# Convolution, Mamba scans, axis-wise selective scans and dynamic filtering on images

A Trainium2 kernel in raw Bass, and a series of changes to it. Each change is traced through the code, then its result is given.

The kernel runs as phases that pass data through DRAM tensors and an SBUF image `acc`; the printed changes concern `phase_axis`. There each tile of 512 tokens is processed as 96 units in six groups of 16, and one engine block each for vector, scalar, gpsimd and tensor walks the same unit numbers. For a unit, the tensor engine spreads rows into two-bank `pb` and `pc`, the scalar engine fills `rv` and `av`, the vector engine forms a product, updates `rv` and scans in `bv`, gpsimd multiplies `rv` by `bv`, and the tensor engine adds the result into `py`. Between units the vector, scalar and tensor engines prepare the next tile through one shared PSUM buffer `pf`, handed over with `s_ff` (filled) and `s_fe` (free). Ordering between engines comes from explicit semaphore waits, so each engine's own issue order decides what can be waiting behind what.

## The inputs

The reference program's inputs, by name, type and shape:

~~~text
x: float32 [4, 64, 64, 64]
L0_conv_dwh_w: float32 [64, 1, 3, 1]
L0_conv_dwh_b: float32 [64]
L0_conv_dww_w: float32 [64, 1, 1, 3]
L0_conv_dww_b: float32 [64]
L0_conv_conv_w: float32 [64, 64, 1, 1]
L0_conv_conv_b: float32 [64]
L0_conv_bn_g: float32 [64]
L0_conv_bn_b: float32 [64]
L0_conv_bn_m: float32 [64]
L0_conv_bn_v: float32 [64]
L0_conv_ln_g: float32 [64]
L0_conv_ln_b: float32 [64]
L0_conv_in_proj_w: float32 [256, 64]
L0_conv_convd_w: float32 [128, 1, 4]
L0_conv_convd_b: float32 [128]
L0_conv_x_proj_w: float32 [36, 128]
L0_conv_dt_proj_w: float32 [128, 4]
L0_conv_dt_proj_b: float32 [128]
L0_conv_A_log: float32 [128, 16]
L0_conv_Dp: float32 [128]
L0_conv_out_proj_w: float32 [64, 128]
L1_conv_hd_w: float32 [96, 64]
L1_conv_hm_in_w: float32 [384, 96]
L1_conv_hm_conv_w: float32 [192, 1, 4]
L1_conv_hm_conv_b: float32 [192]
L1_conv_hm_xproj_w: float32 [198, 192]
L1_conv_hm_dproj_w: float32 [192, 6]
L1_conv_hm_dproj_b: float32 [192]
L1_conv_hm_A_log: float32 [192, 96]
L1_conv_hm_D: float32 [192]
L1_conv_hm_out_w: float32 [96, 192]
L1_conv_hu_w: float32 [64, 96]
L1_conv_hn_gamma: float32 [64]
L1_conv_hn_beta: float32 [64]
L1_conv_hn_mean: float32 [64]
L1_conv_hn_var: float32 [64]
L1_conv_wd_w: float32 [96, 64]
L1_conv_wm_in_w: float32 [384, 96]
L1_conv_wm_conv_w: float32 [192, 1, 4]
L1_conv_wm_conv_b: float32 [192]
L1_conv_wm_xproj_w: float32 [198, 192]
L1_conv_wm_dproj_w: float32 [192, 6]
L1_conv_wm_dproj_b: float32 [192]
L1_conv_wm_A_log: float32 [192, 96]
L1_conv_wm_D: float32 [192]
L1_conv_wm_out_w: float32 [96, 192]
L1_conv_wu_w: float32 [64, 96]
L1_conv_wn_gamma: float32 [64]
L1_conv_wn_beta: float32 [64]
L1_conv_wn_mean: float32 [64]
L1_conv_wn_var: float32 [64]
L2_conv_w1: float32 [32, 64, 3, 3]
L2_conv_b1: float32 [32]
L2_conv_w2: float32 [9, 32, 1, 1]
L2_conv_b2: float32 [9]
L3_conv_in_proj_w: float32 [256, 64]
L3_conv_conv_w: float32 [128, 4]
L3_conv_conv_b: float32 [128]
L3_conv_x_proj_w: float32 [36, 128]
L3_conv_dt_proj_w: float32 [128, 4]
L3_conv_dt_proj_b: float32 [128]
L3_conv_A_log: float32 [128, 16]
L3_conv_D: float32 [128]
L3_conv_out_proj_w: float32 [64, 128]
L3_conv_proj_w: float32 [64, 64]
L3_conv_proj_b: float32 [64]
L3_conv_ln_g: float32 [64]
L3_conv_ln_b: float32 [64]
~~~

## The kernel

This version passes the check below. Parts that the changes do not touch are left out, as marked.

~~~python
from contextlib import ExitStack
import numpy as np
import concourse.bass as bass
from concourse import mybir
F32 = mybir.dt.float32
BF16 = mybir.dt.bfloat16
ALU = mybir.AluOpType
ACT = mybir.ActivationFunctionType
AX_X = mybir.AxisListType.X
B, C, H, W = 4, 64, 64, 64
L = H * W
NT = B * L
TOK = 512
ROWS = TOK // W
TPB = L // TOK
TILES = NT // TOK
HT = TILES // 2
HIST = 3
SLOT = HIST + TOK
PADR = 2 * H + 3
PADW = W + 2
D = 128
NS = 16
RANK = 4
DX = 192
NX = 96
RX = 6
EX = 96
JB = DX // 64
G16 = NX // 16
SEQ = 64
NSEQ = TOK // SEQ
RESET = 1.0e5
HALF_LOG = 0.5 * float(np.log(1.0e6))
def image_row(b2, rb):
    return b2 * (H + 1) + rb * ROWS
def phase_conv_norm(nc, sem, ident_in, w, x, seq_s, hn_s):
    with ExitStack() as ctx:
        def sb(name, shape):
            return ctx.enter_context(nc.sbuf_tensor("a_" + name, shape, F32))
        def ps(name, shape):
            return ctx.enter_context(nc.psum_tensor("a_" + name, shape, F32))
# ... lines 43 to 66 left out
        DWH_B, DWW_B, CONV_B, BN_G, BN_B, BN_M, BN_V, LN_G, LN_B, TH, TW = 0, 1, 2, 3, 4, 5, 6, 7, 8, 9, 12
# ... lines 68 to 73 left out
        PREP = 12
        with nc.Block() as block:
            @block.sync
            def _(sp):
# ... lines 78 to 90 left out
                with sp.Fori(0, 2) as b2:
                    with sp.Fori(0, TPB) as rb:
# ... lines 93 to 99 left out
                        for g in range(2):
                            sp.dma_start(hn_s[:, bass.ds(b2 * TPB + rb + g * HT, 1), HIST:SLOT],
                                         hn[g * C:(g + 1) * C, :].unsqueeze(1)).then_inc(s_out, 16)
                        for g in range(2):
                            sp.dma_start(hn_s[:, bass.ds(b2 * TPB + rb + g * HT + 1, 1), 0:HIST],
                                         hn[g * C:(g + 1) * C, TOK - HIST:TOK].unsqueeze(1)).then_inc(s_out, 16)
                sp.wait_ge(s_out, 16 * (B + 6 * HT))
                for t in range(0, TILES, TPB):
# ... lines 108 to 112 left out
                def step(ins):
                    k[0] += 1
                    ins.then_inc(s_dve, 1)
                    dve.wait_ge(s_dve, k[0])
# ... lines 117 to 155 left out
            def _(act):
# ... lines 157 to 163 left out
                with act.Fori(0, HT) as i:
                    act.wait_ge(s_conv, i + 1)
                    act.wait_ge(s_out, i * 96 + 16 * B)
                    a.activation(seq[:], pc[:], ACT.Relu, bias=shift[:], scale=scale[:]).then_inc(s_seq, 1)
                    act.wait_ge(s_mean, i + 1)
                    a.activation(sq[:], pm[:], ACT.Square).then_inc(s_sq, 1)
# ... lines 170 to 174 left out
            def _(pe):
                t = nc.tensor
                pe.wait_ge(s_dve, 7)
                t.matmul(pb[:, 0:1], plain[:], sumb[:], start=True, stop=True).then_inc(s_bias, 1)
                pe.wait_ge(s_img, 16 * B)
                with pe.Fori(0, 2) as b2:
# ... lines 181 to 192 left out
def phase_mamba(nc, sem, ident_in, tag, w, u_s, res_s, out_s, reset, final):
    with ExitStack() as ctx:
        def sb(name, shape, dtype=F32):
            return ctx.enter_context(nc.sbuf_tensor(tag + name, shape, dtype))
        def ps(name, shape):
            return ctx.enter_context(nc.psum_tensor(tag + name, shape, F32))
        GV, LAG = 8, 4
        UB = 4
# ... lines 201 to 203 left out
        CB, DTB, DP, AL = 0, 1, 2, 3
# ... lines 205 to 267 left out
        NW = 10 + (3 if final else 0)
        def tiles(eng):
            yield 0, 0, False, True
            with eng.Fori(0, TILES // 2 - 1) as m:
                for k in (1, 2):
                    yield m * 2 + k, k % 2, True, True
            yield TILES - 1, 1, True, False
        with nc.Block() as block:
# ... lines 276 to 287 left out
                def load_input(i, p):
                    sync.dma_start(u[0:C, p:p + 1, :], u_s[:, bass.ds(i, 1), :]).then_inc(s_u[p], 16)
                    sync.dma_start(u[C:128, p:p + 1, 0:SLOT - 1], u_s[:, bass.ds(i, 1), 1:SLOT]).then_inc(s_u[p], 16)
                def load_residual(i, p):
                    sync.dma_start(res[:, p, :], res_s[:, bass.ds(i * TOK, TOK)]).then_inc(s_res[p], 16)
                def store(i):
                    sync.dma_start(out_s[:, bass.ds(i * TOK, TOK)], ot[:]).then_inc(s_out, 16)
# ... lines 295 to 310 left out
            def _(dve):
                v = nc.vector
                k = [0]
                def step(ins):
                    k[0] += 1
                    ins.then_inc(s_prep, 1)
                    dve.wait_ge(s_prep, k[0])
# ... lines 318 to 350 left out
                def silu(T):
                    dve.wait_ge(s_tanh, 2 * T + 1)
                    v.tensor_scalar(v0[:], pf[:], cbh[:, 0:1], None, ALU.add).then_inc(s_v, 1)
                    dve.wait_ge(s_v, T + 1)
                    v.scalar_tensor_tensor(xc[:], th[:], 1.0, v0[:], ALU.add, ALU.mult).then_inc(s_xc, 1)
                def gates(T, tp):
                    dve.wait_ge(s_tanh, 2 * T + 2)
                    v.scalar_tensor_tensor(gate[:, tp], tg[:], 1.0, pg[:], ALU.add, ALU.mult).then_inc(s_gate, 1)
                def remainder(T, tp):
                    dve.wait_ge(s_hi, T + 1)
                    v.tensor_tensor(rest[:], pf[:], bc[:, tp], ALU.subtract).then_inc(s_rest, 1)
                def low(T, tp):
                    dve.wait_ge(s_mid, T + 1)
                    v.tensor_tensor(bc[32:64, tp], rest[32:64], bc[32:64, tp], ALU.subtract).then_inc(s_bc, 1)
                def steps(T, tp):
                    dve.wait_ge(s_sp, T + 1)
                    v.tensor_tensor(dt[:, tp], dt[:, tp], sp[:], ALU.add).then_inc(s_dt, 1)
                    dve.wait_ge(s_dt, T + 1)
                    v.tensor_tensor(dx[:, tp], dt[:, tp], xc[:], ALU.mult).then_inc(s_dx, 1)
                def gated(T, tp):
                    dve.wait_ge(s_y, (T + 1) * NS + GV)
                    v.tensor_tensor(yz[:], py[:, tp], gate[:, tp], ALU.mult).then_inc(s_yz, 1)
                def residual_ready(T, tp):
                    dve.wait_ge(s_res[tp], T * 8 + (16 if tp == 0 else 8))
                def out_plain(T, tp):
                    dve.wait_ge(s_o, T + 1)
                    dve.wait_ge(s_out, 16 * T + 16)
                    residual_ready(T, tp)
                    v.tensor_tensor(ot[:], py[0:C, tp], res[:, tp], ALU.add).then_inc(s_done, 1)
                def norm(T):
                    dve.wait_ge(s_rs, T + 1)
                    v.tensor_tensor(n3[:], n1[:], n2[:], ALU.mult).then_inc(s_pn, 1)
                    dve.wait_ge(s_pn, 3 * T + 1)
                    v.tensor_scalar(n1[:], n3[:], half[:, 1:2], half[:, 2:3], ALU.mult, ALU.add).then_inc(s_pn, 1)
# ... lines 385 to 391 left out
                def product(i, p, n):
                    un = i * NS + n
                    dve.wait_ge(s_bb, un + 1)
                    dve.wait_ge(s_h, un + 1)
                    v.tensor_tensor(bv[:, n % UB, :], pb[:, n % 2, :], dx[:, p], ALU.mult).then_inc(s_b, 1)
                def scan(i, n):
                    un = i * NS + n
                    dve.wait_ge(s_b, un + 3)
                    dve.wait_ge(s_a, un + 1)
                    v.tensor_tensor_scan(hs[:, n, :], av[:, n % UB, :], bv[:, n % UB, :], st[:, n:n + 1],
                                         ALU.mult, ALU.add).then_inc(s_h, 1)
                silu(0)
                gates(0, 0)
# ... lines 405 to 407 left out
                for i, p, before, behind in tiles(dve):
# ... lines 409 to 429 left out
                    scan(i, NS - 1)
                    dve.wait_ge(s_h, i * NS + NS + UB)
                    v.tensor_scalar(st[:], hs[:, :, TOK - 1], keep[:, bass.ds(i, 1)], None, ALU.mult).then_inc(s_st, 1)
                    dve.wait_ge(s_st, i + 1)
# ... lines 434 to 442 left out
            def _(act):
# ... lines 444 to 447 left out
                def tanhs(T):
                    act.wait_ge(s_xz, T + 1)
                    a.activation(th[:], pf[:], ACT.Tanh, bias=cbh[:, 0:1]).then_inc(s_tanh, 1)
                    a.activation(tg[:], pg[:], ACT.Tanh).then_inc(s_tanh, 1)
                def high(T, tp):
                    act.wait_ge(s_rows, T + 1)
                    a.activation(bc[:, tp], pf[:], ACT.Copy).then_inc(s_hi, 1)
                def softplus(T, tp):
                    act.wait_ge(s_dtp, T + 1)
                    a.activation(sp[:], pg[:], ACT.Abs, bias=cols[:, DTB:DTB + 1]).then_inc(s_act, 1)
                    a.activation(dt[:, tp], pg[:], ACT.Relu, bias=cols[:, DTB:DTB + 1])
                    act.wait_ge(s_act, 2 * T + 1)
                    a.activation(sp[:], sp[:], ACT.Exp, scale=-1.0).then_inc(s_act, 1)
                def middle(T, tp):
                    act.wait_ge(s_rest, T + 1)
                    a.activation(bc[0:64, tp], rest[0:64], ACT.Copy).then_inc(s_mid, 1)
                def log(T):
                    act.wait_ge(s_act, 2 * T + 2)
                    a.activation(sp[:], sp[:], ACT.Ln, bias=1.0).then_inc(s_sp, 1)
                def squares(T, tp):
                    act.wait_ge(s_o, T + 1)
                    a.activation(n1[:], py[0:C, tp], ACT.Identity, bias=half[:, 0:1])
                    a.activation(n2[:], py[0:C, tp], ACT.Square, bias=half[:, 0:1]).then_inc(s_sq, 1)
                def rsqrt(T, tp):
                    act.wait_ge(s_var, T + 1)
                    a.activation(n2[:], py[0:C, tp], ACT.Ln, bias=eps[0:C, :]).then_inc(s_sq, 1)
                    act.wait_ge(s_sq, 2 * T + 2)
                    a.activation(n2[:], n2[:], ACT.Exp, scale=-0.5).then_inc(s_rs, 1)
                def tanh_out(T):
                    act.wait_ge(s_pn, 3 * T + 2)
                    a.activation(n2[:], n1[:], ACT.Tanh).then_inc(s_tn, 1)
# ... lines 479 to 483 left out
                for i, p, before, behind in tiles(act):
                    act.wait_ge(s_dt, i + 1)
                    for n in range(NS):
                        un = i * NS + n
                        act.wait_ge(s_h, un + 1)
                        a.activation(av[:, n % UB, :], dt[:, p], ACT.Exp, scale=amat[:, n:n + 1]).then_inc(s_a, 1)
                        act.wait_ge(s_cb, un + 1)
                        act.wait_ge(s_g, un + 1)
                        a.activation(cv[:, n % UB, :], pc[:, n % 2, :], ACT.Copy).then_inc(s_c, 1)
                        if before and n == 6 and final:
                            squares(i - 1, 1 - p)
# ... lines 495 to 512 left out
            @block.gpsimd
            def _(pool):
                g = nc.gpsimd
                for i, p, before, behind in tiles(pool):
                    for n in range(NS):
                        un = i * NS + n
                        pool.wait_ge(s_h, un + 1 + UB)
                        pool.wait_ge(s_c, un + 3)
                        pool.wait_ge(s_y, un + 1)
                        g.tensor_tensor(gv[:, n % GV, :], hs[:, n, :], cv[:, n % UB, :], ALU.mult).then_inc(s_g, 1)
            @block.tensor
            def _(pe):
# ... lines 525 to 527 left out
                if final:
# ... lines 529 to 531 left out
                    pe.wait_ge(s_wps, 4)
                    t.matmul(pb[:, 0, 0:C], opw[:], pjc[:], start=True, stop=True).then_inc(s_wps, 1)
                pe.wait_ge(s_ready, 1)
                def in_proj(T, tp, first):
                    pe.wait_ge(s_u[tp], T * 16 + (32 if tp == 0 else 16))
                    if not first:
                        pe.wait_ge(s_rest, T)
                    for m in range(2):
                        t.matmul(pf[:], tapw[:, m, :], u[:, tp, 2 * m:2 * m + TOK], start=(m == 0), stop=(m == 1))
                def gate_proj(T, tp, first):
                    if not first:
                        pe.wait_ge(s_act, 2 * T)
                    t.matmul(pg[:], gatew[:], u[0:C, tp, HIST:SLOT], start=True, stop=True).then_inc(s_xz, 1)
                def x_proj(T):
                    pe.wait_ge(s_xc, T + 1)
                    t.matmul(pf[:], wbc[:].rearrange("p a n -> p (a n)"), xc[:], start=True, stop=True).then_inc(s_rows, 1)
                def dt_proj(T):
                    pe.wait_ge(s_gate, T + 1)
                    t.matmul(pg[:], wdt[:], xc[:], start=True, stop=True).then_inc(s_dtp, 1)
                def out_proj(T, tp):
                    pe.wait_ge(s_yz, T + 1)
                    t.matmul(py[0:C, tp], outT[:], yz[:], start=True, stop=True).then_inc(s_o, 1)
                def variance(T, tp):
                    pe.wait_ge(s_sq, 2 * T + 1)
                    t.matmul(py[:, tp], mean[:], n2[:], start=True, stop=True).then_inc(s_var, 1)
                def add(i, p, n):
                    pe.wait_ge(s_g, i * NS + n + 1 + UB)
                    t.matmul(py[:, p], ident[:], gv[:, n % GV, :], start=False, stop=(n == NS - 1),
                             skip_group_check=True).then_inc(s_y, 1)
# ... lines 561 to 564 left out
                for i, p, before, behind in tiles(pe):
                    pe.wait_ge(s_bc, i + 1)
                    for n in range(NS):
                        un = i * NS + n
                        pe.wait_ge(s_b, un + 1)
                        t.matmul(pb[:, n % 2, :], sel[:, n, :], bc[:, p], start=True, stop=True).then_inc(s_bb, 1)
                        pe.wait_ge(s_c, un + 1)
                        t.matmul(pc[:, n % 2, :], sel[:, NS + n, :], bc[:, p], start=True, stop=True).then_inc(s_cb, 1)
                        if n >= LAG:
                            add(i, p, n - LAG)
# ... lines 575 to 595 left out
def phase_axis(nc, sem, ident_in, tag, w, x_s, acc, vertical):
    with ExitStack() as ctx:
        def sb(name, shape, dtype=F32):
            return ctx.enter_context(nc.sbuf_tensor(tag + name, shape, dtype))
        def ps(name, shape):
            return ctx.enter_context(nc.psum_tensor(tag + name, shape, F32))
        JT = JB * TOK
# ... lines 603 to 610 left out
        TAP, CB, DTB, DP = 0, 4, 5, 6
# ... lines 612 to 649 left out
        BC_FILLS = [[(0, g) for g in range(4)], [(1, g) for g in range(4)], [(0, 4), (1, 4), (0, 5), (1, 5)]]
        F_X, F_DT, F_BC = 0, JB, 2 * JB
        F_Z = F_BC + len(BC_FILLS)
        FRONT = F_O = F_Z + JB
        NF = FRONT + 1
        AT = HT
        LAG = 2
        def tiles(eng):
            with eng.Fori(0, 2) as b2:
                with eng.Fori(0, AT // 4) as rb:
                    for p in range(2):
                        yield b2, rb, p, b2 * (AT // 2) + rb * 2 + p
# ... lines 662 to 670 left out
        NW = 1 + 2 + 1 + 2 + 1 + 2 + 1 + 2 * (1 + 1 + 1 + 1)
        with nc.Block() as block:
            @block.sync
            def _(sp):
                def ld(dst, src):
                    sp.dma_start(dst, src).then_inc(s_w, 16)
# ... lines 677 to 689 left out
                def stack_pieces(T):
                    for m, fill in enumerate(BC_FILLS):
                        sp.wait_ge(s_low, 3 * T + m + 1)
                        if m == 2:
                            sp.wait_ge(s_rc, T * NX + 2)
                        for k, (kind, g) in enumerate(fill):
                            for a in range(3):
# ... lines 697 to 721 left out
            def _(dve):
                v = nc.vector
                k = [0]
                def step(ins):
                    k[0] += 1
                    ins.then_inc(s_prep, 1)
                    dve.wait_ge(s_prep, k[0])
# ... lines 729 to 774 left out
                def conv(T, base, first, j):
                    if j > 0 or not first:
                        dve.wait_ge(s_xc, T * JB + j)
                    dve.wait_ge(s_fe, base + F_X + j + 2)
                    for n in range(4):
                        src = xpad[:, :, n:n + SEQ]
                        tap = cols[:, j, TAP + n:TAP + n + 1]
                        if n == 0:
                            ins = v.tensor_scalar(seqs(cvb[:]), src, tap, cols[:, j, CB:CB + 1], ALU.mult, ALU.add)
                        else:
                            dve.wait_ge(s_cv, (T * JB + j) * 3 + n)
                            ins = v.scalar_tensor_tensor(seqs(cvb[:]), src, tap, seqs(cvb[:]), ALU.mult, ALU.add)
                        ins.then_inc(s_cv if n < 3 else s_v, 1)
                def silu(T, j):
                    dve.wait_ge(s_v, T * JB + j + 1)
                    dve.wait_ge(s_th, T * JB + j + 1)
                    v.scalar_tensor_tensor(xc[:, j, :], th[:], 1.0, cvb[:], ALU.add, ALU.mult).then_inc(s_xc, 1)
                def gates(T, tp, j):
                    dve.wait_ge(s_tz, T * JB + j + 1)
                    v.scalar_tensor_tensor(gate[:, tp, j, :], tz[:], 1.0, pf[:], ALU.add, ALU.mult).then_inc(s_fe, 1)
                def steps(T, tp):
                    dtt, sf = dt[:, tp], sfx[:, tp]
                    dve.wait_ge(s_sp, T + 1)
                    v.tensor_tensor(dtt, dtt, sf, ALU.add).then_inc(s_dt, 1)
                    dve.wait_ge(s_dt, T + 1)
                    v.tensor_tensor(dx[:, tp], dtt, xc[:], ALU.mult)
                    for j in range(JB):
                        last = v.tensor_tensor_scan(sf[:, j, :], mask[:], dtt[:, j, :], 0.0, ALU.mult, ALU.add)
                    last.then_inc(s_pf, 1)
                    dve.wait_ge(s_pf, 3 * T + 1)
                    v.memset(dtt.rearrange("p j (s l) -> p j s l", l=SEQ)[:, :, :, 0], RESET)
                    s4 = sf.rearrange("p j (s l) -> p j s l", l=SEQ)
                    v.tensor_copy(tot[:], s4[:, :, :, SEQ - 1]).then_inc(s_pf, 1)
                    dve.wait_ge(s_pf, 3 * T + 2)
                    for j in range(JB):
                        last = v.tensor_tensor(s4[:, j], s4[:, j], tot[:, j, :].unsqueeze(2).broadcast_to([128, NSEQ, SEQ]),
                                               ALU.subtract)
                    last.then_inc(s_pf, 1)
                    dve.wait_ge(s_pf, 3 * T + 3)
                    v.memset(mark[:, 8:9], 0.0).then_inc(s_rdy, 1)
                def remainder(T, base, m):
                    if m > 0:
                        dve.wait_ge(s_low, 3 * T + m)
                    dve.wait_ge(s_hi, 3 * T + m + 1)
                    v.tensor_tensor(rest[:], pf[:], pieces[:, m, 0, :], ALU.subtract).then_inc(s_fe, 1)
                def low(T, m):
                    dve.wait_ge(s_mid, 3 * T + m + 1)
                    v.tensor_tensor(pieces[:, m, 2, :], rest[:], pieces[:, m, 1, :], ALU.subtract).then_inc(s_low, 1)
                def unit(i, p, q, n):
                    un = i * NX + q * 16 + n
                    b3 = bv[:, n % 4, :].rearrange("p (j t) -> p j t", j=JB)
                    r3 = rv[:, n % 4, :].rearrange("p (j t) -> p j t", j=JB)
                    dve.wait_ge(s_bb, un + 1)
                    dve.wait_ge(s_g, un + 1)
                    v.tensor_tensor(b3, dx[:, p], pb[:, n % 2, :].unsqueeze(1).broadcast_to([128, JB, TOK]),
                                    ALU.mult).then_inc(s_b, 1)
                    dve.wait_ge(s_t, un + 1)
                    dve.wait_ge(s_cb, un + 1)
                    v.scalar_tensor_tensor(r3, r3, 1.0, pc[:, n % 2, :].unsqueeze(1).broadcast_to([128, JB, TOK]),
                                           ALU.add, ALU.mult).then_inc(s_rc, 1)
                    dve.wait_ge(s_a, un + 1)
                    dve.wait_ge(s_b, un + 3)
                    v.tensor_tensor_scan(bv[:, n % 4, :], av[:, n % 2, :], bv[:, n % 4, :], 0.0,
                                         ALU.mult, ALU.add).then_inc(s_h, 1)
                for j in range(JB):
                    conv(0, 0, True, j)
                    silu(0, j)
                steps(0, 0)
                for m in range(3):
                    remainder(0, 0, m)
                    low(0, m)
                for j in range(JB):
                    gates(0, 0, j)
                for b2, rb, p, i in tiles(dve):
                    for n in range(16):
                        unit(i, p, 0, n)
                        for j in range(JB):
                            if n == 6 + 2 * j:
                                silu(i + 1, j)
                            if n == 4 + 2 * j:
                                conv(i + 1, FRONT + NF * i, False, j)
                    steps(i + 1, 1 - p)
                    with dve.Fori(1, G16 - 1) as q:
                        for n in range(16):
                            unit(i, p, q, n)
                    for n in range(16):
                        unit(i, p, G16 - 1, n)
                        for m in range(3):
                            if n == 1 + 3 * m:
                                remainder(i + 1, FRONT + NF * i, m)
                            if n == 3 + 3 * m:
                                low(i + 1, m)
                        for j in range(JB):
                            if n == 10 + 2 * j:
                                gates(i + 1, 1 - p, j)
                    dve.wait_ge(s_y, (i + 1) * NX + 4)
                    v.tensor_tensor(gate[:, p], gate[:, p], py[:], ALU.mult).then_inc(s_yz, 1)
                    dve.wait_ge(s_o, i + 1)
                    v.memset(mark[:, 10:11], 0.0).then_inc(s_fe, 1)
                    if vertical:
                        v.memset(mark[:, 9:10], 0.0).then_inc(s_done, 1)
                    else:
                        v.tensor_tensor(tz[:], tz[:], xt[:, p, :], ALU.add).then_inc(s_ac, 1)
                        dve.wait_ge(s_ac, i + 1)
                        image = acc[:, bass.ds(1 + b2 * (H + 1) + (rb * 2 + p) * ROWS, ROWS), 1:1 + W]
                        v.tensor_tensor(image, image, tz[:].rearrange("p (r c) -> p r c", c=W),
                                        ALU.add).then_inc(s_done, 1)
            @block.scalar
            def _(act):
                a = nc.scalar
                act.wait_ge(s_prep, 1)
                act.wait_ge(s_w, 16 * NW)
                a.activation(bsc[:, 3:4], bn[:, 3:4], ACT.Ln, bias=consts[:, 1:2]).then_inc(s_act, 1)
                act.wait_ge(s_act, 1)
                a.activation(bsc[:, 3:4], bsc[:, 3:4], ACT.Exp, scale=-0.5).then_inc(s_aexp, 1)
                act.wait_ge(s_aexp, 2)
                a.activation(amat[:], amat[:], ACT.Exp).then_inc(s_aexp, 1)
                act.wait_ge(s_done, 2)
                def copy(T, base, first, j):
                    act.wait_ge(s_ff, base + F_X + j + 1)
                    if j > 0 or not first:
                        act.wait_ge(s_v, T * JB + j)
                    a.activation(xpad[:, :, HIST:HIST + SEQ], pf[:].rearrange("p (s l) -> p s l", l=SEQ),
                                 ACT.Copy).then_inc(s_fe, 1)
                def tanh_x(T, first, j):
                    if j > 0 or not first:
                        act.wait_ge(s_xc, T * JB + j)
                    act.wait_ge(s_v, T * JB + j + 1)
                    a.activation(th[:], cvb[:], ACT.Tanh).then_inc(s_th, 1)
                def tanh_z(T, base, j):
                    act.wait_ge(s_ff, base + F_Z + j + 1)
                    act.wait_ge(s_done, T + 1)
                    a.activation(tz[:], pf[:], ACT.Tanh).then_inc(s_tz, 1)
# ... lines 908 to 913 left out
                def log(T, tp):
                    act.wait_ge(s_act, 2 * JB * T + 2 * JB + 1)
                    a.activation(sfx[:, tp], sfx[:, tp], ACT.Ln, bias=1.0).then_inc(s_sp, 1)
                def high(T, base, m):
                    act.wait_ge(s_ff, base + F_BC + m + 1)
                    a.activation(pieces[:, m, 0, :], pf[:], ACT.Copy).then_inc(s_hi, 1)
                def middle(T, base, m):
                    act.wait_ge(s_fe, base + F_BC + m + 2)
                    a.activation(pieces[:, m, 1, :], rest[:], ACT.Copy).then_inc(s_mid, 1)
                def unit(i, p, q, n):
                    un = i * NX + q * 16 + n
                    at = q * 16 + n
                    act.wait_ge(s_y, un + 1)
                    for j in range(JB):
                        ins = a.activation(rv[:, n % 4, j * TOK:(j + 1) * TOK], sfx[:, p, j, :], ACT.Tanh,
                                           bias=consts[:, 0:1], scale=amh[:, j, bass.ds(at, 1)])
                    ins.then_inc(s_t, 1)
                    act.wait_ge(s_h, un + 1)
                    for j in range(JB):
                        ins = a.activation(av[:, n % 2, j * TOK:(j + 1) * TOK], dt[:, p, j, :], ACT.Exp,
                                           scale=amat[:, j, bass.ds(at, 1)])
                    ins.then_inc(s_a, 1)
                for j in range(JB):
                    copy(0, 0, True, j)
                    tanh_x(0, True, j)
                for j in range(JB):
                    softplus(0, 0, 0, j)
                log(0, 0)
                for m in range(3):
                    high(0, 0, m)
                    middle(0, 0, m)
                for j in range(JB):
                    tanh_z(0, 0, j)
                for b2, rb, p, i in tiles(act):
                    base = FRONT + NF * i
                    act.wait_ge(s_rdy, i + 1)
                    for n in range(16):
                        unit(i, p, 0, n)
                        for j in range(JB):
                            if n == 5 + 2 * j:
                                tanh_x(i + 1, False, j)
                            if n == 4 + 2 * j:
                                copy(i + 1, base, False, j)
                            if n == 12 + j:
                                softplus(i + 1, base, 1 - p, j)
                    log(i + 1, 1 - p)
                    with act.Fori(1, G16 - 1) as q:
                        for n in range(16):
                            unit(i, p, q, n)
                    for n in range(16):
                        unit(i, p, G16 - 1, n)
                        for m in range(3):
                            if n == 1 + 3 * m:
                                high(i + 1, base, m)
                            if n == 3 + 3 * m:
                                middle(i + 1, base, m)
                        for j in range(JB):
                            if n == 10 + 2 * j:
                                tanh_z(i + 1, base, j)
                    act.wait_ge(s_ff, base + NF)
                    if vertical:
                        rows = acc[:, bass.ds(1 + b2 * (H + 1), H), bass.ds(1 + (rb * 2 + p) * NSEQ, NSEQ)]
                        a.activation(rows.rearrange("p h w -> p w h"), pf[:].rearrange("p (w h) -> p w h", h=H),
                                     ACT.Identity, bias=bsc[:, 1:2], scale=bsc[:, 0:1]).then_inc(s_o, 1)
                    else:
                        a.activation(tz[:], pf[:], ACT.Identity, bias=bsc[:, 1:2], scale=bsc[:, 0:1]).then_inc(s_o, 1)
            @block.gpsimd
            def _(pool):
                for b2, rb, p, i in tiles(pool):
                    with pool.Fori(0, G16) as q:
                        for n in range(16):
                            un = i * NX + q * 16 + n
                            pool.wait_ge(s_rc, un + 3)
                            pool.wait_ge(s_h, un + 3)
                            nc.gpsimd.tensor_tensor(rv[:, n % 4, :], rv[:, n % 4, :], bv[:, n % 4, :],
                                                    ALU.mult).then_inc(s_g, 1)
            @block.tensor
            def _(pe):
                t = nc.tensor
                pe.wait_ge(s_w, 16 * NW)
                t.matmul(pf[:, 0:2 * DX], down2, inT, start=True, stop=True).then_inc(s_wps, 1)
                for kk in range(JB):
                    t.matmul(py[:, kk, 0:DX], xpr2[:, kk].rearrange("r g d -> r (g d)"), dtT, start=True,
                             stop=True).then_inc(s_wps, 1)
                for j in range(JB):
                    t.matmul(pb[:, j % 2, (j // 2) * 64:(j // 2) * 64 + 64], outw2[:, j].rearrange("e g d -> e (g d)"),
                             upT, start=True, stop=True).then_inc(s_wps, 1)
                def front_free(base, f):
                    pe.wait_ge(s_fe, base + f + 1)
                def in_proj(base, tp, j):
                    front_free(base, F_X + j if j < JB else F_Z + j - JB)
                    xin = xt[:, tp, :]
                    if vertical:
                        xin = xin.rearrange("p (h w) -> p w h", w=NSEQ)
                    t.matmul(pf[:].rearrange("p (a b) -> p a b", b=SEQ) if vertical else pf[:], inw[:, j, :], xin,
                             start=True, stop=True).then_inc(s_ff, 1)
                def dt_proj(T, base, j):
                    if j == 0:
# ... lines 1012 to 1016 left out
                def bc_proj(base, m):
                    front_free(base, F_BC + m)
                    for kk in range(JB):
                        mm = t.matmul(pf[:], wbc[:, kk, 4 * m:4 * m + 4].rearrange("p s g n -> p (s g n)"),
                                      xc[:, kk, :], start=(kk == 0), stop=(kk == JB - 1))
                    mm.then_inc(s_ff, 1)
                def spread(i, q, n):
                    un = i * NX + q * 16 + n
                    lhsT = sel[:, n % 16].rearrange("p g d -> p (g d)")
                    pe.wait_ge(s_b, un + 1)
                    t.matmul(pb[:, n % 2, :], lhsT, bc[:, bass.ds(q + n // 16, 1), :].squeeze(1),
                             start=True, stop=True).then_inc(s_bb, 1)
                    pe.wait_ge(s_rc, un + 1)
                    t.matmul(pc[:, n % 2, :], lhsT, bc[:, bass.ds(q + (G16 + n // 16), 1), :].squeeze(1),
                             start=True, stop=True).then_inc(s_cb, 1)
                def add(i, q, n):
                    pe.wait_ge(s_g, i * NX + q * 16 + n + 5)
                    for j in range(JB):
                        mm = t.matmul(py[:, j, :], ident[:], rv[:, n % 4, j * TOK:(j + 1) * TOK], start=False,
                                      stop=True, skip_group_check=True)
                    mm.then_inc(s_y, 1)
                def open_tile(i):
                    for j in range(JB):
                        t.matmul(py[:, j, :], diag_d[:, j, :], xc[:, j, :], start=True, stop=False, skip_group_check=True)
# ... lines 1041 to 1053 left out
                for b2, rb, p, i in tiles(pe):
                    base = FRONT + NF * i
                    for n in range(16):
                        if n == 15:
                            pe.wait_ge(s_bc[1], 16 * 12 * (i + 1))
                        spread(i, 0, n + 1)
                        if n >= LAG:
                            add(i, 0, n - LAG)
                        for j in range(JB):
                            if n == 3 and j == 0:
                                pe.wait_ge(s_x[1 - p], 32 * (b2 * (AT // 4) + rb) + 32 * (p + 1))
                            if n == 3 + 2 * j:
                                in_proj(base, 1 - p, j)
                            if n == 11 + j:
                                dt_proj(i + 1, base, j)
                    with pe.Fori(1, G16 - 1) as q:
                        for n in range(16):
                            spread(i, q, n + 1)
                            add(i, q, n - LAG)
                    for n in range(16):
                        if n < 15:
                            spread(i, G16 - 1, n + 1)
                        add(i, G16 - 1, n - LAG)
                        for j in range(JB):
                            if n == 9 + 2 * j:
                                in_proj(base, 1 - p, JB + j)
                            if n == 3 * j:
                                bc_proj(base, j)
                    for n in range(16 - LAG, 16):
                        add(i, G16 - 1, n)
                    pe.wait_ge(s_yz, i + 1)
                    front_free(base, F_O)
                    for j in range(JB):
                        mm = t.matmul(pf[:], wo[:, j, :], gate[:, p, j, :], start=(j == 0), stop=(j == JB - 1))
                    mm.then_inc(s_ff, 1)
                    pe.wait_ge(s_bc[0], 16 * 24 * (i + 2))
                    spread(i + 1, 0, 0)
                    open_tile(i + 1)
def phase_filter(nc, sem, ident_in, w, acc, x_s, slots_s):
    with ExitStack() as ctx:
        def sb(name, shape):
            return ctx.enter_context(nc.sbuf_tensor("f_" + name, shape, F32))
        def ps(name, shape):
            return ctx.enter_context(nc.psum_tensor("f_" + name, shape, F32))
        MID, K9, BLK = C // 2, 9, TOK // 128
        ident = sb("ident", [128, 128])
        w1T = sb("w1T", [128, K9, MID])
        w1 = sb("w1", [128, K9, 2, MID])
        w2T = sb("w2T", [2 * MID, K9])
        w2 = sb("w2", [2 * MID, 2, K9])
        b1 = sb("b1", [2 * MID, 1])
# ... lines 1105 to 1121 left out
        s_w, s_prep, s_done, s_out = sem("f_weights"), sem("f_prep_step"), sem("f_tile_done"), sem("f_stored")
        s_h, s_h1, s_h2, s_l, s_d = sem("f_conv1"), sem("f_biased"), sem("f_leaky"), sem("f_logits"), sem("f_dve_step")
        s_lx, s_ex, s_p, s_t, s_wt = sem("f_shifted"), sem("f_exp"), sem("f_softmax"), sem("f_transposed"), sem("f_weights_t")
        s_wb, s_pr, s_sum = sem("f_weight_bcast"), sem("f_product"), sem("f_summed")
        NW = 1 + 2 * 3 + 1
        OUTS = 6
        with nc.Block() as block:
            @block.sync
            def _(sp):
# ... lines 1131 to 1136 left out
                with sp.Fori(0, 2) as b2:
                    with sp.Fori(0, TPB) as rb:
                        i = b2 * TPB + rb
                        sp.wait_ge(s_done, i + 2)
                        for g in range(2):
                            q = slice(g * C, (g + 1) * C)
                            t = b2 * TPB + rb + g * HT
                            sp.dma_start(x_s[:, bass.ds(t * TOK, TOK)], ot[q, :]).then_inc(s_out, 16)
                            sp.dma_start(slots_s[:, bass.ds(t, 1), HIST:SLOT], ot[q, :].unsqueeze(1)).then_inc(s_out, 16)
                            sp.dma_start(slots_s[:, bass.ds(t + 1, 1), 0:HIST],
                                         ot[q, TOK - HIST:TOK].unsqueeze(1)).then_inc(s_out, 16)
                sp.dma_start(slots_s[:, 0, 0:HIST], zero[:]).then_inc(s_out, 16)
                sp.wait_ge(s_out, 16 * OUTS * (HT + 1) + 16)
            @block.vector
            def _(dve):
                v = nc.vector
                k = [0]
                def step(ins):
                    k[0] += 1
                    ins.then_inc(s_prep, 1)
                    dve.wait_ge(s_prep, k[0])
# ... lines 1158 to 1169 left out
                STEPS = 4
                with dve.Fori(0, 2) as b2:
                    with dve.Fori(0, TPB) as rb:
# ... lines 1173 to 1177 left out
                        v.tensor_tensor(lg[:], pl[:, 0:BLK * 2 * K9].rearrange("p (m n) -> p m n", n=K9),
                                        b2r[:].unsqueeze(1).broadcast_to([128, BLK * 2, K9]), ALU.add).then_inc(s_d, 1)
                        dve.wait_ge(s_d, i * STEPS + 1)
                        v.tensor_reduce(mx[:], lg[:], AX_X, ALU.max).then_inc(s_d, 1)
# ... lines 1182 to 1214 left out
            def _(act):
                a = nc.scalar
                act.wait_ge(s_w, 16 * NW)
                with act.Fori(0, HT) as i:
                    act.wait_ge(s_h, i + 1)
                    a.activation(h1[:], ph[0:2 * MID, :], ACT.Identity, bias=b1[:]).then_inc(s_h1, 1)
                    act.wait_ge(s_lx, i + 1)
                    a.activation(ex[:], lg[:], ACT.Exp).then_inc(s_ex, 1)
                    act.wait_ge(s_t, i + 1)
                    a.activation(wt[:], pt[0:2 * K9, :], ACT.Copy).then_inc(s_wt, 1)
            @block.tensor
            def _(pe):
                t = nc.tensor
                def conv(i, r):
                    if not isinstance(i, int) or i > 0:
                        pe.wait_ge(s_h1, i)
                    for n in range(K9):
                        mm = t.matmul(ph[0:2 * MID, :], w1[:, n].rearrange("p g m -> p (g m)"),
                                      acc[:, bass.ds(r + n // 3, ROWS), n % 3:n % 3 + W],
                                      start=(n == 0), stop=(n == K9 - 1))
                    mm.then_inc(s_h, 1)
                def weights(i, next_row):
                    pe.wait_ge(s_h2, i + 1)
# ... lines 1238 to 1244 left out
                    for m in range(BLK):
                        mm = t.matmul(pt[0:2 * K9, m * 128:(m + 1) * 128],
                                      lg[:, 2 * m:2 * m + 2, :].rearrange("p g n -> p (g n)"), ident[:],
                                      start=True, stop=True)
                    mm.then_inc(s_t, 1)
                    pe.wait_ge(s_wt, i + 1)
                    for n in range(K9):
# ... lines 1252 to 1261 left out
def phase_clear(nc, sem, acc):
    s_clear = sem("acc_cleared")
    with nc.Block() as block:
        @block.vector
        def _(dve):
            nc.vector.memset(acc[:], 0.0).then_inc(s_clear, 1)
            dve.wait_ge(s_clear, 1)
def build(nc, ins, out):
    seq_s = nc.dram_tensor("seq_s", [C, NT], F32).ap()
    hn_s = nc.dram_tensor("hn_s", [C, TILES + 1, SLOT], F32).ap()
    first_s = nc.dram_tensor("first_s", [C, NT], F32).ap()
    filt_s = nc.dram_tensor("filt_s", [C, NT], F32).ap()
    slots_s = nc.dram_tensor("slots_s", [C, TILES + 1, SLOT], F32).ap()
    ident = ins["ident"]
    def part(prefix):
        return {k[len(prefix):]: v for k, v in ins.items() if k.startswith(prefix)}
    def run(phase, *args, **kw):
        with nc.cleanup_on_exit():
            phase(nc, lambda name: nc.alloc_semaphore(name=name), *args, **kw)
    run(phase_conv_norm, ident, ins, ins["x"], seq_s, hn_s)
    run(phase_mamba, ident, "m0_", part("M0_"), hn_s, seq_s, first_s, reset=True, final=False)
    with nc.sbuf_tensor("acc", [128, PADR, PADW], F32) as acc:
# ... lines 1284 to 1290 left out
    def cc(*xs):
        return np.ascontiguousarray(np.concatenate([x.reshape(x.shape[0], -1) for x in xs], axis=1))
# ... lines 1293 to 1330 left out
def kernel(**inputs):
# ... lines 1332 to 1335 left out
    for name, a in layouts(inputs).items():
        arrays[f"in_{name}"] = a
        ins[name] = nc.dram_tensor(f"in_{name}", a.shape, mybir.dt.from_np(a.dtype), kind="ExternalInput").ap()
    out = nc.dram_tensor("out_0", (C, NT), F32, kind="ExternalOutput").ap()
# ... lines 1340 to 1344 left out
~~~

## The check

Each version is built for the chip and then run in the instruction-level simulator with its race detector on. The run must end, and the outputs must be finite and agree with the reference within bounds. A version can fail by a data race (a PSUM bank conflict among them), a semaphore race, a deadlock, NaN or inf, wrong values, a read of memory that it has not written, or a refusal by the build. The simulator fills memory that was never written with NaN and refuses most reads of bytes that still belong to an earlier tile.

## Change 1, to the kernel above

~~~diff
--- before.py
+++ after.py
@@ -963,9 +963,9 @@
                     for n in range(16):
                         unit(i, p, G16 - 1, n)
                         for m in range(3):
-                            if n == 1 + 3 * m:
+                            if n == 1 + 4 * m:
                                 high(i + 1, base, m)
-                            if n == 3 + 3 * m:
+                            if n == 4 + 4 * m:
                                 middle(i + 1, base, m)
                         for j in range(JB):
                             if n == 10 + 2 * j:
~~~

In the last group of sixteen units in `phase_axis`, the scalar engine calls `high` after units 1, 5 and 9 and `middle` after units 4, 8 and 12. Two things are to be checked: whether each `high` gives `remainder` its `s_hi` without needing later vector work, and whether each `middle` gives `low` its `s_mid` without the scalar `unit` calls before it needing scans behind that `low`.

On the vector engine `remainder` follows units 1, 4 and 7, and `low` follows units 3, 6 and 9. Gpsimd reads scan `un` once `s_h` is at `un + 3`, so scan `un` makes that count. A scalar `unit` n waits with `act.wait_ge(s_h, un + 1)`, which is the scan of unit n - 2. The `high` calls after scalar units 5 and 9 thus need scans 3 and 7, and the first needs only the previous group. Every one of these precedes the `remainder` in question, so `s_hi` arrives.

`low` waits with `dve.wait_ge(s_mid, 3 * T + m + 1)`. For m = 0, `middle` follows scalar unit 4 and needs scan 2. For m = 1 it follows unit 8 and needs scan 6, the last one before that `low`. For m = 2 it follows unit 12 and needs scan 10.

Let u be the first unit of the group. Scan 9 leaves `s_h` at u + 12, and scalar unit 12 needs u + 13. Vector unit 10 stands behind `low` 2, which waits for `middle` 2, which stands behind scalar unit 12. Neither engine can move.

Verdict: it deadlocks.

Result: the version deadlocked.

~~~text
DeadlockException: Deadlock detected!
simulate(): machine quiescent with 14 timeline(s) still parked — deadlock:
  Core 0: ACT waits for DVE, DVE waits for ACT.
  The program has branches, so an instruction said to be still to come may never run.
  Core 0: ACT is stuck at I-5294 (Activation, kernel.py:933): h_states (Sem129) is 92 and must be >= 93. DVE I-2939 (TensorScalarPtr, kernel.py:837) adds 1 on each pass of its loop, and DVE is stuck in that loop at I-3521; 95 more instructions would add to it.
  Core 0: DVE is stuck at I-3521 (TensorTensor, kernel.py:822): h_bc_middle (Sem109) is 5 and must be >= 6. ACT I-5201 (Activation, kerne
~~~

## Change 2, to the kernel above

This one passes the check and is taken as given; later changes start from it.

~~~diff
--- before.py
+++ after.py
@@ -820,22 +820,27 @@
                 def low(T, m):
                     dve.wait_ge(s_mid, 3 * T + m + 1)
                     v.tensor_tensor(pieces[:, m, 2, :], rest[:], pieces[:, m, 1, :], ALU.subtract).then_inc(s_low, 1)
-                def unit(i, p, q, n):
+                def pair(i, p, q, n):
                     un = i * NX + q * 16 + n
-                    b3 = bv[:, n % 4, :].rearrange("p (j t) -> p j t", j=JB)
-                    r3 = rv[:, n % 4, :].rearrange("p (j t) -> p j t", j=JB)
-                    dve.wait_ge(s_bb, un + 1)
-                    dve.wait_ge(s_g, un + 1)
-                    v.tensor_tensor(b3, dx[:, p], pb[:, n % 2, :].unsqueeze(1).broadcast_to([128, JB, TOK]),
-                                    ALU.mult).then_inc(s_b, 1)
-                    dve.wait_ge(s_t, un + 1)
-                    dve.wait_ge(s_cb, un + 1)
-                    v.scalar_tensor_tensor(r3, r3, 1.0, pc[:, n % 2, :].unsqueeze(1).broadcast_to([128, JB, TOK]),
-                                           ALU.add, ALU.mult).then_inc(s_rc, 1)
-                    dve.wait_ge(s_a, un + 1)
-                    dve.wait_ge(s_b, un + 3)
-                    v.tensor_tensor_scan(bv[:, n % 4, :], av[:, n % 2, :], bv[:, n % 4, :], 0.0,
-                                         ALU.mult, ALU.add).then_inc(s_h, 1)
+                    for m in range(2):
+                        k4 = (n + m) % 4
+                        dve.wait_ge(s_bb, un + m + 1)
+                        dve.wait_ge(s_g, un + m + 1)
+                        v.tensor_tensor(bv[:, k4, :].rearrange("p (j t) -> p j t", j=JB), dx[:, p],
+                                        pb[:, m, :].unsqueeze(1).broadcast_to([128, JB, TOK]),
+                                        ALU.mult).then_inc(s_b, 1)
+                    for m in range(2):
+                        r3 = rv[:, (n + m) % 4, :].rearrange("p (j t) -> p j t", j=JB)
+                        dve.wait_ge(s_t, un + m + 1)
+                        dve.wait_ge(s_cb, un + m + 1)
+                        v.scalar_tensor_tensor(r3, r3, 1.0, pc[:, m, :].unsqueeze(1).broadcast_to([128, JB, TOK]),
+                                               ALU.add, ALU.mult).then_inc(s_rc, 1)
+                    for m in range(2):
+                        k4 = (n + m) % 4
+                        dve.wait_ge(s_a, un + m + 1)
+                        dve.wait_ge(s_b, un + m + 3)
+                        v.tensor_tensor_scan(bv[:, k4, :], av[:, m, :], bv[:, k4, :], 0.0,
+                                             ALU.mult, ALU.add).then_inc(s_h, 1)
                 for j in range(JB):
                     conv(0, 0, True, j)
                     silu(0, j)
@@ -846,8 +851,8 @@
                 for j in range(JB):
                     gates(0, 0, j)
                 for b2, rb, p, i in tiles(dve):
-                    for n in range(16):
-                        unit(i, p, 0, n)
+                    for n in range(0, 16, 2):
+                        pair(i, p, 0, n)
                         for j in range(JB):
                             if n == 6 + 2 * j:
                                 silu(i + 1, j)
@@ -855,18 +860,19 @@
                                 conv(i + 1, FRONT + NF * i, False, j)
                     steps(i + 1, 1 - p)
                     with dve.Fori(1, G16 - 1) as q:
-                        for n in range(16):
-                            unit(i, p, q, n)
-                    for n in range(16):
-                        unit(i, p, G16 - 1, n)
-                        for m in range(3):
-                            if n == 1 + 3 * m:
-                                remainder(i + 1, FRONT + NF * i, m)
-                            if n == 3 + 3 * m:
-                                low(i + 1, m)
-                        for j in range(JB):
-                            if n == 10 + 2 * j:
-                                gates(i + 1, 1 - p, j)
+                        for n in range(0, 16, 2):
+                            pair(i, p, q, n)
+                    for n in range(0, 16, 2):
+                        pair(i, p, G16 - 1, n)
+                        for k in (n, n + 1):
+                            for m in range(3):
+                                if k == 1 + 3 * m:
+                                    remainder(i + 1, FRONT + NF * i, m)
+                                if k == 3 + 3 * m:
+                                    low(i + 1, m)
+                            for j in range(JB):
+                                if k == 10 + 2 * j:
+                                    gates(i + 1, 1 - p, j)
                     dve.wait_ge(s_y, (i + 1) * NX + 4)
                     v.tensor_tensor(gate[:, p], gate[:, p], py[:], ALU.mult).then_inc(s_yz, 1)
                     dve.wait_ge(s_o, i + 1)
@@ -950,7 +956,7 @@
                     for n in range(16):
                         unit(i, p, 0, n)
                         for j in range(JB):
-                            if n == 5 + 2 * j:
+                            if n == 7 + 2 * j:
                                 tanh_x(i + 1, False, j)
                             if n == 4 + 2 * j:
                                 copy(i + 1, base, False, j)
@@ -984,7 +990,7 @@
                         for n in range(16):
                             un = i * NX + q * 16 + n
                             pool.wait_ge(s_rc, un + 3)
-                            pool.wait_ge(s_h, un + 3)
+                            pool.wait_ge(s_h, un + (4 if n % 2 == 0 else 3))
                             nc.gpsimd.tensor_tensor(rv[:, n % 4, :], rv[:, n % 4, :], bv[:, n % 4, :],
                                                     ALU.mult).then_inc(s_g, 1)
             @block.tensor
~~~

## Change 3, on top of change 2

~~~diff
--- before.py
+++ after.py
@@ -864,15 +864,14 @@
                             pair(i, p, q, n)
                     for n in range(0, 16, 2):
                         pair(i, p, G16 - 1, n)
-                        for k in (n, n + 1):
-                            for m in range(3):
-                                if k == 1 + 3 * m:
-                                    remainder(i + 1, FRONT + NF * i, m)
-                                if k == 3 + 3 * m:
-                                    low(i + 1, m)
-                            for j in range(JB):
-                                if k == 10 + 2 * j:
-                                    gates(i + 1, 1 - p, j)
+                        for m in range(3):
+                            if n == 2 + 4 * m:
+                                remainder(i + 1, FRONT + NF * i, m)
+                            if n == 4 + 4 * m:
+                                low(i + 1, m)
+                        for j in range(JB):
+                            if n == 10 + 2 * j:
+                                gates(i + 1, 1 - p, j)
                     dve.wait_ge(s_y, (i + 1) * NX + 4)
                     v.tensor_tensor(gate[:, p], gate[:, p], py[:], ALU.mult).then_inc(s_yz, 1)
                     dve.wait_ge(s_o, i + 1)
@@ -969,9 +968,9 @@
                     for n in range(16):
                         unit(i, p, G16 - 1, n)
                         for m in range(3):
-                            if n == 1 + 3 * m:
+                            if n == 1 + 4 * m:
                                 high(i + 1, base, m)
-                            if n == 3 + 3 * m:
+                            if n == 4 + 4 * m:
                                 middle(i + 1, base, m)
                         for j in range(JB):
                             if n == 10 + 2 * j:
@@ -1083,7 +1082,7 @@
                         for j in range(JB):
                             if n == 9 + 2 * j:
                                 in_proj(base, 1 - p, JB + j)
-                            if n == 3 * j:
+                            if n == 4 * j:
                                 bc_proj(base, j)
                     for n in range(16 - LAG, 16):
                         add(i, G16 - 1, n)
~~~

In the last group of `phase_axis`, `remainder`, `low`, `high`, `middle` and `bc_proj` all move to a spacing of four units. Two things are to be checked: whether each `middle` raises `s_mid` without needing vector work behind the `low` that waits for it, and whether `front_free` in the gate `in_proj` calls can be met without spreads that the tensor engine issues after them.

`middle` follows scalar units 4, 8 and 12. Scalar unit n waits for the scan of unit n - 2, so these need scans 2, 6 and 10. `middle` also waits with `act.wait_ge(s_fe, base + F_BC + m + 2)`, raised by `remainder` after pairs 2, 6 and 10. The `low` calls stand after pairs 4, 8 and 12, so nothing needed lies behind them. This place holds.

In iteration n the tensor engine issues `spread` n + 1, then `add`, then any gate `in_proj`. The first gate call is at n = 9. `F_Z` is 9, so `front_free` waits for `s_fe` at `base` + 10. With `F_BC` = 6, that count is the `remainder` of m = 2, which follows pair 10.

Pair 10 holds units 10 and 11, and its second product waits at `dve.wait_ge(s_bb, un + m + 1)` for `spread` 11. That `spread` belongs to iteration 10, behind the blocked `in_proj`. `s_fe` stays at `base` + 9 and `s_bb` stays one short. The scalar engine joins the circle: `tanh_z` 0 after unit 10 waits for that same `in_proj`, and scalar unit 11, which pair 10 also needs, stands behind it.

Verdict: it deadlocks.

Result: the version deadlocked.

~~~text
DeadlockException: Deadlock detected!
simulate(): machine quiescent with 13 timeline(s) still parked — deadlock:
  Core 0: PE waits for ACT, ACT waits for PE.
  The program has branches, so an instruction said to be still to come may never run.
  Core 0: PE is stuck at I-7179 (Matmult, kernel.py:1013): h_front_free (Sem112) is 21 and must be >= 22. ACT I-4422 (Activation, kernel.py:902) adds 1 on each pass of its loop, and ACT is stuck in that loop at I-5274; 25 more instructions would add to it.
  Core 0: ACT is stuck at I-5274 (RegisterAlu, just before kernel.py:912): h_front_full (Sem111) is 21 and must be >= 22. PE I-6696 (Matmult, kernel.py:1013) adds 1 on each pass of its loop, and PE is stuck in that loop at I-7179; 25 more instructions would add to it.
[cut]
~~~

## Change 4, on top of change 2

~~~diff
--- before.py
+++ after.py
@@ -990,7 +990,7 @@
                         for n in range(16):
                             un = i * NX + q * 16 + n
                             pool.wait_ge(s_rc, un + 3)
-                            pool.wait_ge(s_h, un + (4 if n % 2 == 0 else 3))
+                            pool.wait_ge(s_h, un + 3)
                             nc.gpsimd.tensor_tensor(rv[:, n % 4, :], rv[:, n % 4, :], bv[:, n % 4, :],
                                                     ALU.mult).then_inc(s_g, 1)
             @block.tensor
~~~

The gpsimd multiply in `phase_axis` now waits for `s_h` at `un + 3` on every unit, where even units waited for `un + 4`. Two things are to be checked: whether `s_h` at `un + 3` guarantees that the scan of that unit's own `bv` slot has finished, and whether `s_g` still keeps `pair` from overwriting a `bv` slot before gpsimd has read it.

`pair` issues scan `un`, then scan `un + 1`, each with `.then_inc(s_h, 1)`. The scalar engine waits with `act.wait_ge(s_h, un + 1)` before it overwrites `av[:, n % 2, ...]`, last read by scan `un - 2`, so scan `un` brings `s_h` to `un + 3`. The Trainium skill's page "PSUM — Partial Sum Buffer" states that VectorE's queue is strict FIFO and that increments attached to engine instructions fire on completion. At `un + 3` the unit's own slot `bv[:, n % 4, :]` is therefore final. Scan `un + 1` may still be running, but it writes slot (n + 1) % 4. The `rv` operand is covered by `pool.wait_ge(s_rc, un + 3)`.

`add` reads multiply `un` once `s_g` is at `un + 5`, so gpsimd's multiply makes that count. The product of unit `un + m` waits with `dve.wait_ge(s_g, un + m + 1)`, which is multiply `un + m - 4`. There are four slots, and 16 and 96 are multiples of four, so that multiply is the slot's previous reader. Gpsimd's even units wait for one scan fewer, so no new circle can form.

Verdict: it passes the check.

Result: the version passed the check.

## Change 5, on top of change 2

~~~diff
--- before.py
+++ after.py
@@ -864,15 +864,14 @@
                             pair(i, p, q, n)
                     for n in range(0, 16, 2):
                         pair(i, p, G16 - 1, n)
-                        for k in (n, n + 1):
-                            for m in range(3):
-                                if k == 1 + 3 * m:
-                                    remainder(i + 1, FRONT + NF * i, m)
-                                if k == 3 + 3 * m:
-                                    low(i + 1, m)
-                            for j in range(JB):
-                                if k == 10 + 2 * j:
-                                    gates(i + 1, 1 - p, j)
+                        for m in range(3):
+                            if n == 2 + 4 * m:
+                                remainder(i + 1, FRONT + NF * i, m)
+                            if n == 4 + 4 * m:
+                                low(i + 1, m)
+                        for j in range(JB):
+                            if n == 10 + 2 * j:
+                                gates(i + 1, 1 - p, j)
                     dve.wait_ge(s_y, (i + 1) * NX + 4)
                     v.tensor_tensor(gate[:, p], gate[:, p], py[:], ALU.mult).then_inc(s_yz, 1)
                     dve.wait_ge(s_o, i + 1)
@@ -1083,7 +1082,7 @@
                         for j in range(JB):
                             if n == 9 + 2 * j:
                                 in_proj(base, 1 - p, JB + j)
-                            if n == 3 * j:
+                            if n == 4 * j:
                                 bc_proj(base, j)
                     for n in range(16 - LAG, 16):
                         add(i, G16 - 1, n)
~~~

In the last group of `phase_axis`, `remainder`, `low` and `bc_proj` move to a spacing of four units, while `high` and `middle` keep a spacing of three. Two things are to be checked: whether `front_free` in the gate `in_proj` calls can be met without later spreads, and whether each `middle` gets its `s_fe` from a `remainder` that needs no scalar `unit` behind that `middle`.

At n = 9 the tensor engine issues `spread` 10, an `add`, and the first gate `in_proj`, whose `front_free` waits for `s_fe` at `base` + 10. With `F_BC` = 6, that count is `remainder` m = 2, which follows pair 10. That pair's product for unit 11 needs `spread` 11 from iteration 10, behind this `in_proj`. The wait cannot be met, but it concerns units 10 and 11, and an earlier stop exists.

`middle` follows scalar units 3, 6 and 9 and waits with `act.wait_ge(s_fe, base + F_BC + m + 2)`. `remainder` follows pairs 2, 6 and 10. For m = 0, pair 2 needs scalar units 2 and 3, both ahead of `middle` 0. For m = 1, `middle` stands between scalar units 6 and 7 and needs `s_fe` at `base` + 9.

`remainder` 1 follows pair 6, which holds units 6 and 7. The pair's second `rv` update waits at `dve.wait_ge(s_t, un + m + 1)` for the tanh of scalar unit 7, which is issued behind `middle` 1. `s_fe` stays at `base` + 8 and `s_t` one short. Pair 6 precedes pair 10, so this circle closes first.

Verdict: it deadlocks.

Result: the version deadlocked.

~~~text
DeadlockException: Deadlock detected!
simulate(): machine quiescent with 9 timeline(s) still parked — deadlock:
  Core 0: DVE waits for ACT, ACT waits for DVE.
  The program has branches, so an instruction said to be still to come may never run.
  Core 0: DVE is stuck at I-3478 (EventSemaphore, just before kernel.py:836): h_ratio_tanh (Sem126) is 87 and must be >= 88. ACT I-4369 (Activation, kernel.py:933) adds 1 on each pass of its loop, and ACT is stuck in that loop at I-5227; 95 more instructions would add to it.
  Core 0: ACT is stuck at I-5227 (Activation, kernel.py:927): h_front_free (Sem112) is 20 and must be >= 21. DVE I-3443 (TensorTensor, kernel.py:819) adds 1 on each pass of its loop, and DVE is stuck in that loop at I-3478; 25 more instructions would add to it.
[cut]
~~~
